# A change to a kernel

A Trainium2 kernel in raw Bass. Each change is traced through the code before it is run; then its result is given, and at the end why.

## The inputs

The reference program's inputs, by name, type and shape:

~~~text
L0_attn_x: float32 [4, 1024, 256]
L0_attn_W_kvd: float32 [256, 64]
L0_attn_b_kvd: float32 [64]
L0_attn_W_ku: float32 [64, 2048]
L0_attn_b_ku: float32 [2048]
L0_attn_W_vu: float32 [64, 2048]
L0_attn_b_vu: float32 [2048]
L0_attn_W_kr: float32 [64, 1024]
L0_attn_b_kr: float32 [1024]
L0_attn_W_qd: float32 [256, 192]
L0_attn_b_qd: float32 [192]
L0_attn_W_qu: float32 [192, 2048]
L0_attn_b_qu: float32 [2048]
L0_attn_W_qr: float32 [192, 1024]
L0_attn_b_qr: float32 [1024]
L0_attn_W_o: float32 [2048, 256]
L0_attn_b_o: float32 [256]
L0_ffn_weight: float32 [256, 256]
L0_ffn_bias: float32 [256]
~~~

## The kernel

This version passes the check below. Parts that the changes do not touch are left out, as marked.

~~~python
from contextlib import ExitStack
import numpy as np
import concourse.bass as bass
from concourse import mybir
F32 = mybir.dt.float32
F32R = mybir.dt.float32r
BF16 = mybir.dt.bfloat16
ACT = mybir.ActivationFunctionType
ALU = mybir.AluOpType
AX = mybir.AxisListType
ds = bass.ds
P = 128
NB, SEQ, HID = 4, 1024, 256
NH, HD, RD = 16, 128, 64
KVC, QC = 64, 192
NT = SEQ // P
HALF = SEQ // 2
PAIRS = NH // 2
SCALE = float(np.float32(1.0 / np.sqrt(HD + RD)))
EPS = 1e-5
MASKED = 1.0e30
LONG_SHORT = tuple((NT - 1 - n, n) for n in range(NT // 2))
BLOCKS = len(LONG_SHORT)
SCORE_ITEMS = 4
GROUPS = 5
assert all((long + 2) // 2 + (short + 2) // 2 == GROUPS for long, short in LONG_SHORT)
ROPE_K, QUERY_X, QUERY_Y = range(3)
PROJ_ITEMS = 3
PROJECTED_AFTER = {(0, 1): ROPE_K, (0, 3): QUERY_X, (1, 1): QUERY_Y}
LN_STEPS = 9
PHASE_ITEMS = 8
ROPE_OPS, HI_OPS = 10, 4
STEP_ITEMS = BLOCKS * SCORE_ITEMS + PROJ_ITEMS
BATCH_ITEMS = PHASE_ITEMS + PAIRS * STEP_ITEMS
assert BATCH_ITEMS % 2 == 0
WQ = 2 * 2 * P
WK = P
WP_COLS = 2 * WQ + 2 * WK
WV_COLS = 2 * 2 * HID
def build(nc, x, W_kvd, b_kvd, W_ku, b_ku, W_vu, b_vu, W_kr, b_kr, W_qd, b_qd, W_qu, b_qu, W_qr, b_qr,
          W_o, b_o, W_ffn, b_ffn, cos_t, sin_t, out):
    wp_dram = nc.dram_tensor("wp_scratch", (PAIRS, P, WP_COLS), F32R).ap()
    wv_dram = nc.dram_tensor("wv_scratch", (PAIRS, P, WV_COLS), F32R).ap()
    with ExitStack() as ctx:
        def sb(name, shape, dt=F32):
            return ctx.enter_context(nc.sbuf_tensor(name, shape, dt))
        T = dict(
            ident=sb("ident", [P, P]),
            ident_bf=sb("ident_bf", [P, P], BF16),
            mask_bf=sb("mask_bf", [P, P], BF16),
            cos_k=sb("cos_k", [P, SEQ]), sin_k=sb("sin_k", [P, SEQ]),
            scale_x=sb("scale_x", [P, SEQ]), scale_y=sb("scale_y", [P, SEQ]), sin_q=sb("sin_q", [P, SEQ]),
            w_down=sb("w_down", [P, 2, QC + KVC]), b_down=sb("b_down", [P, 2]),
            ffn_t=sb("ffn_t", [P, 2, HID]),
            bias_out=sb("bias_out", [P, HID]),
            bias_p=sb("bias_p", [P, PAIRS, 3]),
            wc=sb("wc", [P, 2, NH]), c0=sb("c0", [P, NH]),
# ... lines 58 to 61 left out
def prepare(nc, T, W_kvd, b_kvd, W_ku, b_ku, W_vu, b_vu, W_kr, b_kr, W_qd, b_qd, W_qu, b_qu, W_qr, b_qr,
            W_o, b_o, W_ffn, b_ffn, cos_t, sin_t, wp_dram, wv_dram):
    with ExitStack() as ctx:
        ctx.enter_context(nc.allow_non_contiguous_dma(reason="biases as columns: a few thousand elements, once"))
        def sb(name, shape, dt=F32):
            return ctx.enter_context(nc.sbuf_tensor(name, shape, dt))
        def sem(name):
            return ctx.enter_context(nc.semaphore(name))
        ident, ident_bf, mask_bf = T["ident"], T["ident_bf"], T["mask_bf"]
        bias_p, wc, c0 = T["bias_p"], T["wc"], T["c0"]
        qu = sb("qu", [P, 2, 2 * HD])
        ku = sb("ku", [P, 2 * HD])
        vu = sb("vu", [P, 2 * HD])
        wo = sb("wo", [P, 2, HID])
        qr = sb("qr", [P, 2, 2 * RD])
        kr = sb("kr", [P, 2 * RD])
        cols = sb("cols", [P, 3, 2])
        turned = sb("turned", [P, 2, 4 * P])
        bvu_wide = sb("bvu_wide", [P, 2, P])
        bprod = sb("bprod", [P, 2])
        ones = sb("ones", [P, P])
        wq_full = sb("wq_full", [P, 2, 2, P])
        wk_full = sb("wk_full", [P, P])
        wv_full = sb("wv_full", [P, 2, HID])
        wp_parts = sb("wp_parts", [P, WP_COLS], F32R)
        wv_parts = sb("wv_parts", [P, 2, 2, HID], F32R)
        ffn = sb("ffn", [P, 2, HID])
        alpha = sb("alpha", [P, 2])
        ffn_bin = sb("ffn_bin", [P, 2, HID])
        b_rows = sb("b_rows", [P, 2, HID])
        turn_ps = ctx.enter_context(nc.psum_tensor("turn_ps", [P, 2, 4 * P], F32))
        fold_ps = ctx.enter_context(nc.psum_tensor("fold_ps", [P, 2, 512], F32))
        bias_ps = ctx.enter_context(nc.psum_tensor("bias_ps", [P, 512], F32))
        ffn_ps = ctx.enter_context(nc.psum_tensor("ffn_ps", [P, 512], F32))
        const_loaded = sem("const_loaded")
        pair_loaded = sem("pair_loaded")
        ident_made = sem("ident_made")
        turned_ps_full = sem("turned_ps_full")
        turned_ready = sem("turned_ready")
        fold_full = sem("fold_full")
        wide_ready = sem("wide_ready")
        rope_cols = sem("rope_cols")
        wq_ready = sem("wq_ready")
        hi_ready = sem("hi_ready")
        parts_ready = sem("parts_ready")
        parts_stored = sem("parts_stored")
        ffn_step = sem("ffn_step")
        ffn_turned = sem("ffn_turned")
        dve_step = sem("dve_step")
        CONST_DMAS = 2 + 2 + 3 + 2 + 1 + 4
        PAIR_DMAS = 3 + 2 + 2 + 1 + 3 + 2 + 3
        block = ctx.enter_context(nc.Block())
        def halves(i):
            return slice(64 * i, 64 * i + 64)
        @block.sync
        def _(sp):
            with sp.Fori(0, PAIRS) as p:
                sp.wait_ge(parts_ready, p * 6)
                two_heads = ds(p * (2 * HD), 2 * HD)
                sp.dma_start(qu[:, 0, :], W_qu[0:P, two_heads]).then_inc(pair_loaded, 16)
                sp.dma_start(wo[:, :, :], W_o[ds(p * (2 * HD), 2 * HD), :].rearrange("(h p) n -> p h n", p=P)).then_inc(pair_loaded, 16)
                sp.dma_start(qr[:, 0, :], W_qr[0:P, ds(p * (2 * RD), 2 * RD)]).then_inc(pair_loaded, 16)
                for i in range(2):
                    sp.dma_start(qu[halves(i), 1, :], W_qu[P:QC, two_heads]).then_inc(pair_loaded, 16)
                    sp.dma_start(ku[halves(i), :], W_ku[:, two_heads]).then_inc(pair_loaded, 16)
                    sp.dma_start(vu[halves(i), :], W_vu[:, two_heads]).then_inc(pair_loaded, 16)
                    sp.dma_start(qr[halves(i), 1, :], W_qr[P:QC, ds(p * (2 * RD), 2 * RD)]).then_inc(pair_loaded, 16)
                    sp.dma_start(kr[halves(i), :], W_kr[:, ds(p * (2 * RD), 2 * RD)]).then_inc(pair_loaded, 16)
                for i, b in enumerate((b_qu, b_ku, b_vu)):
                    sp.dma_start(cols[:, i, :], b[ds(p * (2 * HD), 2 * HD)].rearrange("(h p) -> p h", p=P)).then_inc(pair_loaded, 16)
        @block.gpsimd
        def _(pool):
            def load(to, source):
                pool.dma_start(to, source).then_inc(const_loaded, 16)
            load(T["cos_k"][:, :], cos_t)
            load(T["sin_k"][:, :], sin_t)
            load(T["w_down"][:, :, 0:QC], W_qd.rearrange("(c p) n -> p c n", p=P))
            load(T["w_down"][:, :, QC:QC + KVC], W_kvd.rearrange("(c p) n -> p c n", p=P))
            column = lambda b: b.rearrange("(p a) -> p a", a=1)
            load(T["b_down"][:, 0:1], column(b_qd[0:P]))
            load(T["b_down"][0:64, 1:2], column(b_qd[P:QC]))
            load(T["b_down"][64:P, 1:2], column(b_kvd))
            load(b_rows[:, 0, :], b_o.partition_broadcast(P))
            load(b_rows[:, 1, :], b_ffn.partition_broadcast(P))
            load(ffn[:, :, :], W_ffn.rearrange("(c p) n -> p c n", p=P))
            bq = b_qr.rearrange("(p h d) -> h d p", h=2, d=RD)
            bk = b_kr.rearrange("(p h d) -> h d p", h=2, d=RD)
            for rows, head in ((slice(64, P), 0), (slice(0, 64), 1)):
                load(bias_p[rows, :, ROPE_K], bk[head])
                load(bias_p[rows, :, QUERY_X + head], bq[head])
            pool.memset(ident[:, :], 0.0).then_inc(ident_made, 1)
            pool.memset(mask_bf[:, :], 0.0).then_inc(ident_made, 1)
            pool.memset(ones[:, :], 1.0).then_inc(ident_made, 1)
            pool.wait_ge(ident_made, 3)
            pool.affine_select(out=ident[:, :], in_=ident[:, :], compare_op=ALU.not_equal, fill=1.0, base=0,
                               pattern=[[-1, P]], channel_multiplier=1).then_inc(ident_made, 1)
            pool.affine_select(out=mask_bf[:, :], in_=mask_bf[:, :], compare_op=ALU.is_ge, fill=MASKED, base=0,
                               pattern=[[-1, P]], channel_multiplier=1).then_inc(ident_made, 1)
            pool.wait_ge(ident_made, 5)
            pool.tensor_copy(ident_bf[:, :], ident[:, :]).then_inc(ident_made, 1)
        @block.tensor
        def _(pe):
            pe.wait_ge(ident_made, 6)
            with pe.Fori(0, PAIRS) as p:
                pe.wait_ge(pair_loaded, p * (16 * PAIR_DMAS) + 16 * PAIR_DMAS)
                for h in range(2):
                    pe.transpose(turn_ps[:, h, 0:P], qu[:, 0, h * P:(h + 1) * P], ident[:, :])
                    pe.transpose(turn_ps[:, h, P:2 * P], qu[:, 1, h * P:(h + 1) * P], ident[:, :])
                    pe.transpose(turn_ps[:, h, 2 * P:3 * P], ku[:, h * P:(h + 1) * P], ident[:, :])
                    pe.transpose(turn_ps[:, h, 3 * P:4 * P], vu[:, h * P:(h + 1) * P], ident[:, :]).then_inc(turned_ps_full, 1)
                pe.wait_ge(wide_ready, p * 2 + 2)
                pe.wait_ge(parts_ready, p * 6)
                for h in range(2):
                    pe.wait_ge(turned_ready, p * 2 + h + 1)
                    w = turned[:, h, :]
                    qa, qb, kk, vv = (w[:, i * P:(i + 1) * P] for i in range(4))
                    f = fold_ps[:, h, :]
                    pe.matmul(f[:, 0:64], qa, kk[:, 0:64], start=True, stop=True)
                    pe.matmul(f[:, 64:128], qb, kk[:, 0:64], start=True, stop=True)
                    pe.matmul(f[:, 128:129], qa, cols[:, 1, h:h + 1], start=True, stop=True)
                    pe.matmul(f[:, 129:130], qb, cols[:, 1, h:h + 1], start=True, stop=True)
                    pe.matmul(f[:, 130:131], kk, cols[:, 0, h:h + 1], start=True, stop=True)
                    pe.matmul(f[:, 131:132], ones[:, :], bprod[:, h:h + 1], start=True, stop=True)
                    pe.matmul(f[:, 256:512], vv, wo[:, h, :], start=True, stop=True).then_inc(fold_full, 1)
                for h in range(2):
                    mm = pe.matmul(bias_ps[:, 0:HID], bvu_wide[:, h, :], wo[:, h, :], start=(h == 0), stop=(h == 1))
                mm.then_inc(fold_full, 1)
            pe.wait_ge(ffn_step, 6)
            for o in range(2):
                for i in range(2):
                    mm = pe.transpose(ffn_ps[:, i * HID + o * P:i * HID + (o + 1) * P], ffn_bin[:, o, i * P:(i + 1) * P], ident[:, :])
            mm.then_inc(ffn_turned, 1)
        @block.scalar
        def _(act):
            with act.Fori(0, PAIRS) as p:
                for h in range(2):
                    act.wait_ge(turned_ps_full, p * 2 + h + 1)
                    act.activation(turned[:, h, :], turn_ps[:, h, :], ACT.Identity).then_inc(turned_ready, 1)
                act.wait_ge(parts_ready, p * 6)
                act.activation(wq_full[:, 0, :, 64:P], qr[:, :, 0:RD], ACT.Identity)
                act.activation(wq_full[:, 1, :, 0:64], qr[:, :, RD:2 * RD], ACT.Identity)
                act.activation(wk_full[:, 64:P], kr[:, 0:RD], ACT.Identity)
                act.activation(wk_full[:, 0:64], kr[:, RD:2 * RD], ACT.Identity).then_inc(rope_cols, 1)
                act.wait_ge(wq_ready, p * 2 + 2)
                act.wait_ge(rope_cols, p + 1)
                act.wait_ge(parts_stored, p * 32)
                act.activation(wp_parts[:, 0:WQ], wq_flat(wq_full), ACT.Identity).then_inc(hi_ready, 1)
                act.activation(wp_parts[:, 2 * WQ:2 * WQ + WK], wk_full[:, :], ACT.Identity).then_inc(hi_ready, 1)
                act.activation(wv_parts[:, :, 0, :], wv_full[:, :, :], ACT.Identity).then_inc(hi_ready, 1)
                act.wait_ge(hi_ready, p * 3 + 3)
                act.wait_ge(parts_ready, p * 6 + 6)
                act.dma_start(wp_dram[ds(p, 1)].rearrange("a p c -> p (a c)").bitcast(F32), wp_parts[:, :].bitcast(F32)).then_inc(parts_stored, 16)
                act.dma_start(wv_dram[ds(p, 1)].rearrange("a p c -> p (a c)").bitcast(F32),
                              wv_parts[:, :, :, :].rearrange("p a b c -> p (a b c)").bitcast(F32)).then_inc(parts_stored, 16)
            act.wait_ge(parts_stored, PAIRS * 32)
        @block.vector
        def _(dve):
            dve.wait_ge(const_loaded, 16 * CONST_DMAS)
            dve.tensor_reduce(alpha[:, :], ffn[:, :, :], AX.X, ALU.add, apply_absolute_value=True).then_inc(ffn_step, 1)
            dve.tensor_scalar(ffn_bin[:, :, :], ffn[:, :, :], 0.0, 2.0, ALU.is_ge, ALU.mult).then_inc(ffn_step, 1)
            dve.wait_ge(ffn_step, 2)
            dve.tensor_scalar(alpha[:, :], alpha[:, :], 1.0 / HID, None, ALU.mult).then_inc(ffn_step, 1)
            dve.wait_ge(ffn_step, 3)
            for o in range(2):
                last = dve.tensor_scalar(ffn_bin[:, o, :], ffn_bin[:, o, :], 1.0, alpha[:, o:o + 1], ALU.subtract, ALU.mult)
            last.then_inc(ffn_step, 1)
            dve.wait_ge(ffn_step, 4)
            dve.tensor_tensor(ffn_bin[:, :, :], ffn_bin[:, :, :], ffn[:, :, :], ALU.subtract).then_inc(ffn_step, 1)
            dve.wait_ge(ffn_step, 5)
            dve.tensor_tensor(ffn_bin[:, :, :], ffn_bin[:, :, :], ffn[:, :, :], ALU.add).then_inc(ffn_step, 1)
            for scale_t, content, rope in ((T["scale_x"], slice(0, 64), slice(64, P)), (T["scale_y"], slice(64, P), slice(0, 64))):
                dve.memset(scale_t[content, :], -SCALE)
                dve.tensor_scalar(scale_t[rope, :], T["cos_k"][rope, :], -SCALE, None, ALU.mult)
            dve.tensor_scalar(T["sin_q"][:, :], T["sin_k"][:, :], -SCALE, None, ALU.mult)
            dve.tensor_tensor(T["bias_out"][:, :], b_rows[:, 0, :], b_rows[:, 1, :], ALU.add).then_inc(dve_step, 1)
            with dve.Fori(0, PAIRS) as p:
                dve.wait_ge(pair_loaded, p * (16 * PAIR_DMAS) + 16 * PAIR_DMAS)
                dve.tensor_copy(bvu_wide[:, :, :], cols[:, 2, :].unsqueeze(2).to_broadcast([P, 2, P])).then_inc(wide_ready, 1)
                dve.tensor_tensor(bprod[:, :], cols[:, 0, :], cols[:, 1, :], ALU.mult).then_inc(wide_ready, 1)
                dve.wait_ge(rope_cols, p + 1)
                for h in range(2):
                    dve.wait_ge(fold_full, p * 3 + h + 1)
                    f = fold_ps[:, h, :]
                    to = 64 * h
                    dve.tensor_copy(wq_full[:, h, :, to:to + 64], f[:, 0:128].rearrange("p (b c) -> p b c", b=2))
                    dve.tensor_copy(bias_p[to:to + 64, ds(p, 1), QUERY_X + h], f[to:to + 64, 130:131])
                    dve.tensor_scalar(wc[:, :, ds(p * 2 + h, 1)], f[:, 128:130].rearrange("p (b c) -> p b c", b=2), SCALE, None, ALU.mult)
                    dve.tensor_scalar(c0[:, ds(p * 2 + h, 1)], f[:, 131:132], SCALE, None, ALU.mult)
                    dve.tensor_copy(wv_full[:, h, :], f[:, 256:512]).then_inc(wq_ready, 1)
                dve.wait_ge(fold_full, p * 3 + 3)
                dve.wait_ge(dve_step, p + 1)
                dve.tensor_tensor(T["bias_out"][:, :], bias_ps[:, 0:HID], T["bias_out"][:, :], ALU.add).then_inc(dve_step, 1)
                dve.wait_ge(hi_ready, p * 3 + 3)
                hi = wp_parts[:, :].bitcast(F32)
                dve.tensor_tensor(wp_parts[:, WQ:2 * WQ], wq_flat(wq_full), hi[:, 0:WQ], ALU.subtract).then_inc(parts_ready, 2)
                dve.tensor_tensor(wp_parts[:, 2 * WQ + WK:], wk_full[:, :], hi[:, 2 * WQ:2 * WQ + WK], ALU.subtract).then_inc(parts_ready, 2)
                dve.tensor_tensor(wv_parts[:, :, 1, :], wv_full[:, :, :], wv_parts[:, :, 0, :].bitcast(F32), ALU.subtract).then_inc(parts_ready, 2)
            dve.wait_ge(ffn_turned, 1)
            dve.tensor_copy(T["ffn_t"][:, :, :].rearrange("p a c -> p (a c)"), ffn_ps[:, :]).then_inc(ffn_step, 1)
def wq_flat(w):
    return w[:, :, :, :].rearrange("p a b c -> p (a b c)")
def layer(nc, T, x, wp_dram, wv_dram, out):
    with ExitStack() as ctx:
        def sb(name, shape, dt=F32):
            return ctx.enter_context(nc.sbuf_tensor(name, shape, dt))
        def sem(name):
            return ctx.enter_context(nc.semaphore(name))
        ident, ident_bf, mask_bf = T["ident"], T["ident_bf"], T["mask_bf"]
        w_down, b_down, bias_p = T["w_down"], T["b_down"], T["bias_p"]
# ... lines 271 to 286 left out
        swapped, k_rope, q_x, q_y = (sb(n, [P, SEQ]) for n in ("swapped", "k_rope", "q_x", "q_y"))
# ... lines 288 to 294 left out
        ring = [ctx.enter_context(nc.psum_tensor(f"ring{i}", [P, SEQ], F32)) for i in range(2)]
        turn = [ctx.enter_context(nc.psum_tensor(f"turn{i}", [P, 512], F32)) for i in range(2)]
        u_ps = ctx.enter_context(nc.psum_tensor("u_ps", [P, 512], F32))
        o_ps = ctx.enter_context(nc.psum_tensor("o_ps", [P, 2, HID], F32))
# ... lines 299 to 306 left out
        swap_done, rope_step, hi_step, k_lo_ready = sem("swap_done"), sem("rope_step"), sem("hi_step"), sem("k_lo_ready")
        min_ready = sem("min_ready")
        exp_ready = sem("exp_ready")
        turn_full, turned_hi, turned_ready = sem("turn_full"), sem("turned_hi"), sem("turned_ready")
# ... lines 311 to 313 left out
        SPREAD_DMAS = 4 + 8
        SWAP_DMAS = 4
        def projected(n, x, last):
            return None if last and n >= BLOCKS else PROJECTED_AFTER.get((n % BLOCKS, x))
# ... lines 318 to 325 left out
        RING_ITEMS = {last: ring_items(last) for last in (False, True)}
        def item_of(n, x, last):
            return RING_ITEMS[last].index((n, x))
        def item_of_projection(step, k, last):
            return RING_ITEMS[last].index((step, k, None))
        def groups_of(n):
            return [(w, qt, kt, min(2, qt + 1 - kt)) for w, qt in enumerate(LONG_SHORT[n % BLOCKS])
                    for kt in range(0, qt + 1, 2)]
        def probs_of(n, w, h):
            long, short = LONG_SHORT[n % BLOCKS]
            return probs[n % 2][h][:, (long + 1) * P * w:][:, 0:((long, short)[w] + 1) * P]
        class At:
            def __init__(self, b, j):
                self.item = b * BATCH_ITEMS + j * (2 * STEP_ITEMS) + FIRST
                self.step = b * PAIRS + j * 2
                self.pair = j * 2
                self.block = b * (PAIRS * BLOCKS) + j * (2 * BLOCKS)
        FIRST = PHASE_ITEMS + PROJ_ITEMS
        def slot_of(i):
            return (FIRST + i) % 2
        @block.sync
        def _(sp):
            def swap(evacuations, m, which):
                sp.wait_ge(evacuated, evacuations)
                if which == 1:
                    sp.wait_ge(rope_step, m * ROPE_OPS + 3)
                for rows, source in ((0, k_rope if which == 0 else q_y), (64, k_rope if which == 0 else q_x)):
                    for a, b in ((rows, rows + 32), (rows + 32, rows)):
                        sp.dma_start(swapped[a:a + 32, :], source[b:b + 32, :]).then_inc(swap_done, 16)
            def load_wp(pair, projected):
                sp.wait_ge(ring_full, projected)
                sp.dma_start(wp[:, :].bitcast(F32), wp_dram[ds(pair, 1)].rearrange("a p c -> p (a c)").bitcast(F32)).then_inc(wp_loaded, 16)
            def load_wv(pair, slot, blocks_done):
                sp.wait_ge(acc_ready, blocks_done * 2)
                sp.dma_start(wv[slot][:, :, :, :].rearrange("p a b c -> p (a b c)").bitcast(F32),
                             wv_dram[ds(pair, 1)].rearrange("a p c -> p (a c)").bitcast(F32)).then_inc(wv_loaded, 16)
            def step(at, slot, last=False):
                m = at.step + slot + 1
                swap(m * PROJ_ITEMS + 1, m, 0)
                swap(m * PROJ_ITEMS + PROJ_ITEMS, m, 1)
                if not last:
                    load_wp(at.pair + slot + 2, at.item + slot * STEP_ITEMS + item_of_projection(0, QUERY_Y, False) + 1)
                load_wv(at.pair + slot + 1, 1 - slot, at.block + slot * BLOCKS)
            with sp.Fori(0, NB) as b:
                at = At(b, 0)
                load_wp(0, b * BATCH_ITEMS + 1)
                load_wv(0, 0, at.block)
                sp.wait_ge(down_hi, b * 2 + 2)
                sp.wait_ge(down_lo, b * 2 + 2)
                for rows, part in ((slice(0, 64), qb_kv_hi), (slice(64, P), qb_kv_lo)):
                    sp.dma_start(qb_stack[rows, :].bitcast(F32), part[0:64, :].bitcast(F32)).then_inc(spread, 16)
                    sp.dma_start(kv_stack[rows, :].bitcast(F32), part[64:P, :].bitcast(F32)).then_inc(spread, 16)
                for s in range(2):
                    for keys, part in ((k_hi[s], qb_kv_hi), (k_lo[s], qb_kv_lo)):
                        sp.dma_start(keys[0][0:64, :].bitcast(F32), part[64:P, :].bitcast(F32)).then_inc(spread, 16)
                        sp.dma_start(keys[1][64:P, :].bitcast(F32), part[64:P, :].bitcast(F32)).then_inc(spread, 16)
                m = b * PAIRS
                swap(m * PROJ_ITEMS + 1, m, 0)
                swap(m * PROJ_ITEMS + PROJ_ITEMS, m, 1)
                load_wp(1, b * BATCH_ITEMS + FIRST)
                with sp.Fori(0, PAIRS // 2 - 1) as j:
                    step(At(b, j), 0)
                    step(At(b, j), 1)
                step(At(b, PAIRS // 2 - 1), 0, last=True)
                sp.wait_ge(acc_ready, (at.block + PAIRS * BLOCKS) * 2)
                sp.dma_start(out[ds(b, 1)].rearrange("a (t p) d -> p (a t) d", p=P), acc[:, :, :]).then_inc(stored, 16)
            sp.wait_ge(stored, 16 * NB)
        @block.gpsimd
        def _(pool):
            def rope(b, k, slot):
                m = b * PAIRS + k
                done = [m * ROPE_OPS]
                def step(to, a, b, op, *waits):
                    pool.wait_ge(rope_step, done[0])
                    for semaphore, value in waits:
                        pool.wait_ge(semaphore, value)
                    pool.tensor_tensor(to, a, b, op).then_inc(rope_step, 1)
                    done[0] = done[0] + 1
                swaps = m * (32 * SWAP_DMAS)
                all_ = (slice(None), slice(None))
                step(k_rope[all_], k_rope[all_], T["cos_k"][all_], ALU.mult, (swap_done, swaps + 16 * SWAP_DMAS))
                step(swapped[all_], swapped[all_], T["sin_k"][all_], ALU.mult)
                step(k_rope[all_], k_rope[all_], swapped[all_], ALU.add)
                step(q_x[all_], q_x[all_], T["scale_x"][all_], ALU.mult, (swap_done, swaps + 32 * SWAP_DMAS))
                step(q_y[all_], q_y[all_], T["scale_y"][all_], ALU.mult)
                step(swapped[all_], swapped[all_], T["sin_q"][all_], ALU.mult)
                for q, rows in ((q_x, slice(64, P)), (q_y, slice(0, 64))):
                    step(q[rows, :], q[rows, :], swapped[rows, :], ALU.add)
                for h, q in ((0, q_x), (1, q_y)):
                    step(q_lo[slot][h][all_], q[all_], q_hi[slot][h][:, :].bitcast(F32), ALU.subtract,
                         (hi_step, m * HI_OPS + 3 + h))
            with pool.Fori(0, NB) as b:
                pool.wait_ge(x_free, b * 2)
                pool.dma_start(x_sb[:, :, :], x[ds(b, 1)].rearrange("a (t p) d -> p (a t) d", p=P)).then_inc(x_loaded, 16)
                pool.wait_ge(xn_ready, b + 1)
                for t in range(NT):
                    pool.tensor_tensor(x_sb[:, t, :], x_sb[:, t, :], T["bias_out"][:, :], ALU.add).then_inc(residual_ready, 1)
                rope(b, 0, 0)
                with pool.Fori(0, PAIRS // 2 - 1) as j:
                    rope(b, j * 2 + 1, 1)
                    rope(b, j * 2 + 2, 0)
                rope(b, PAIRS - 1, 1)
        @block.scalar
        def _(act):
            def evacuate(k, pair, item, slot_ring):
                act.wait_ge(ring_full, item + 1)
                act.activation((k_rope, q_x, q_y)[k][:, :], ring[slot_ring][:, :], ACT.Identity,
                               bias=bias_p[:, ds(pair, 1), k]).then_inc(evacuated, 1)
            def high_keys(m, slot):
                act.wait_ge(rope_step, m * ROPE_OPS + 3)
                for h, rows in ((1, slice(0, 64)), (0, slice(64, P))):
                    act.activation(k_hi[slot][h][rows, :], k_rope[rows, :], ACT.Identity).then_inc(hi_step, 1)
            def high_queries(m, h, slot):
                act.wait_ge(rope_step, m * ROPE_OPS + 7 + h)
                act.activation(q_hi[slot][h][:, :], (q_x, q_y)[h][:, :], ACT.Identity).then_inc(hi_step, 1)
            def exponent(at, n, x):
                h, w = divmod(x, 2)
# ... lines 443 to 447 left out
            def turned_high(at, n, g):
                width, r = groups_of(n)[g][3] * 2 * P, n * GROUPS + g
                act.wait_ge(turn_full, (at.block + n) * GROUPS + g + 1)
                act.activation(probs_hi[:, r % 4, 0:width], turn[r % 2][:, 0:width], ACT.Identity).then_inc(turned_hi, 1)
            def u_high(at, n, w):
                act.wait_ge(u_full, (at.block + n) * 2 + w + 1)
                act.activation(u_hi[w][:, :], u_ps[:, 0:2 * P], ACT.Identity).then_inc(u_hi_ready, 1)
            def double_step(at, first=False, last=False):
                for n in range(2 * BLOCKS + (1 if last else 0)):
# ... lines 457 to 523 left out
            def turned_low(at, n, g):
                width, r = groups_of(n)[g][3] * 2 * P, n * GROUPS + g
                dve.wait_ge(turned_hi, (at.block + n) * GROUPS + g + 1)
                dve.tensor_tensor(probs_lo[:, r % 4, 0:width], turn[r % 2][:, 0:width],
                                  probs_hi[:, r % 4, 0:width].bitcast(F32), ALU.subtract).then_inc(turned_ready, 1)
            def u_low(at, n, w):
                dve.wait_ge(u_hi_ready, (at.block + n) * 2 + w + 1)
                dve.tensor_tensor(u_lo[w][:, :], u_ps[:, 0:2 * P], u_hi[w][:, :].bitcast(F32), ALU.subtract).then_inc(u_ready, 1)
# ... lines 532 to 542 left out
            def low_keys(m, slot):
                for h, rows in ((1, slice(0, 64)), (0, slice(64, P))):
                    dve.wait_ge(hi_step, m * HI_OPS + 2 - h)
                    dve.tensor_tensor(k_lo[slot][h][rows, :], k_rope[rows, :], k_hi[slot][h][rows, :].bitcast(F32),
                                      ALU.subtract).then_inc(k_lo_ready, 1)
# ... lines 548 to 731 left out
            def head_ready(step, h):
                pe.wait_ge(rope_step, step * ROPE_OPS + ROPE_OPS - 1 + h)
                pe.wait_ge(hi_step, step * HI_OPS + HI_OPS - 1 + h)
                pe.wait_ge(k_lo_ready, step * 2 + 2)
# ... lines 736 to 818 left out
_INS = ["L0_attn_x", "L0_attn_W_kvd", "L0_attn_b_kvd", "L0_attn_W_ku", "L0_attn_b_ku", "L0_attn_W_vu", "L0_attn_b_vu",
# ... lines 820 to 825 left out
    cos, sin = np.cos(angle), np.sin(angle)
    return np.concatenate([cos] * 4, 0), np.concatenate([-sin, sin, -sin, sin], 0)
def kernel(**inputs):
# ... lines 829 to 832 left out
    cos_t, sin_t = rope_tables()
    given = [(name, inputs[name]) for name in _INS] + [("cos", cos_t), ("sin", sin_t)]
    for name, a in given:
        a = np.ascontiguousarray(a)
        arrays[f"in_{name}"] = a
        args.append(nc.dram_tensor(f"in_{name}", a.shape, mybir.dt.from_np(a.dtype), kind="ExternalInput").ap())
    out = nc.dram_tensor("out_0", (NB, SEQ, HID), F32, kind="ExternalOutput").ap()
# ... lines 840 to 843 left out
~~~

## The check

Each version is built for the chip and then run in the instruction-level simulator with its race detector on. The run must end, and the outputs must be finite and agree with the reference within bounds. A version can fail by a data race, a semaphore race, a deadlock, NaN or inf, wrong values, a read of memory that it has not written, or a refusal by the build. The simulator fills memory that was never written with NaN and refuses most reads of bytes that still belong to an earlier tile.

## Change 1, to the kernel above

~~~diff
--- before.py
+++ after.py
@@ -48,8 +48,7 @@
             ident=sb("ident", [P, P]),
             ident_bf=sb("ident_bf", [P, P], BF16),
             mask_bf=sb("mask_bf", [P, P], BF16),
-            cos_k=sb("cos_k", [P, SEQ]), sin_k=sb("sin_k", [P, SEQ]),
-            scale_x=sb("scale_x", [P, SEQ]), scale_y=sb("scale_y", [P, SEQ]), sin_q=sb("sin_q", [P, SEQ]),
+            cos=sb("cos", [P, SEQ]), sin=sb("sin", [P, SEQ]),
             w_down=sb("w_down", [P, 2, QC + KVC]), b_down=sb("b_down", [P, 2]),
             ffn_t=sb("ffn_t", [P, 2, HID]),
             bias_out=sb("bias_out", [P, HID]),
@@ -69,86 +68,72 @@
             return ctx.enter_context(nc.semaphore(name))
         ident, ident_bf, mask_bf = T["ident"], T["ident_bf"], T["mask_bf"]
         bias_p, wc, c0 = T["bias_p"], T["wc"], T["c0"]
-        qu = sb("qu", [P, 2, 2 * HD])
-        ku = sb("ku", [P, 2 * HD])
-        vu = sb("vu", [P, 2 * HD])
-        wo = sb("wo", [P, 2, HID])
-        qr = sb("qr", [P, 2, 2 * RD])
-        kr = sb("kr", [P, 2 * RD])
-        cols = sb("cols", [P, 3, 2])
-        turned = sb("turned", [P, 2, 4 * P])
-        bvu_wide = sb("bvu_wide", [P, 2, P])
-        bprod = sb("bprod", [P, 2])
+        wo = sb("wo", [P, NH, HID])
+        qr = sb("qr", [P, 2, NH * RD])
+        kr = sb("kr", [P, NH * RD])
+        cols = sb("cols", [P, 3, NH])
+        bvu_wide = sb("bvu_wide", [P, NH, P])
+        bprod = sb("bprod", [P, NH])
         ones = sb("ones", [P, P])
-        wq_full = sb("wq_full", [P, 2, 2, P])
-        wk_full = sb("wk_full", [P, P])
-        wv_full = sb("wv_full", [P, 2, HID])
-        wp_parts = sb("wp_parts", [P, WP_COLS], F32R)
-        wv_parts = sb("wv_parts", [P, 2, 2, HID], F32R)
+        qu_a, qu_b = sb("qu_a", [P, 4 * HD]), sb("qu_b", [64, 4 * HD])
+        ku, vu = sb("ku", [64, 4 * HD]), sb("vu", [64, 4 * HD])
+        QA, QB, VU, KU = (slice(i * P, (i + 1) * P) for i in range(4))
+        KU_BKU = slice(3 * P + 64, 4 * P + 1)
+        turned = [sb(f"turned{i}", [P, 2, 4 * P + 1]) for i in range(2)]
+        wq_full = [sb(f"wq_full{i}", [P, 2, 2, P]) for i in range(2)]
+        wk_full = [sb(f"wk_full{i}", [P, P]) for i in range(2)]
+        wv_full = [sb(f"wv_full{i}", [P, 2, HID]) for i in range(2)]
+        wp_parts = [sb(f"wp_parts{i}", [P, WP_COLS], F32R) for i in range(2)]
+        wv_parts = [sb(f"wv_parts{i}", [P, 2, 2, HID], F32R) for i in range(2)]
         ffn = sb("ffn", [P, 2, HID])
         alpha = sb("alpha", [P, 2])
         ffn_bin = sb("ffn_bin", [P, 2, HID])
         b_rows = sb("b_rows", [P, 2, HID])
-        turn_ps = ctx.enter_context(nc.psum_tensor("turn_ps", [P, 2, 4 * P], F32))
+        turn_ps = [ctx.enter_context(nc.psum_tensor(f"turn_ps{i}", [P, 2, 4 * P], F32)) for i in range(2)]
         fold_ps = ctx.enter_context(nc.psum_tensor("fold_ps", [P, 2, 512], F32))
         bias_ps = ctx.enter_context(nc.psum_tensor("bias_ps", [P, 512], F32))
         ffn_ps = ctx.enter_context(nc.psum_tensor("ffn_ps", [P, 512], F32))
-        const_loaded = sem("const_loaded")
-        pair_loaded = sem("pair_loaded")
+        const_loaded, whole_loaded, turn_loaded = sem("const_loaded"), sem("whole_loaded"), sem("turn_loaded")
         ident_made = sem("ident_made")
-        turned_ps_full = sem("turned_ps_full")
-        turned_ready = sem("turned_ready")
+        wide_ready = sem("wide_ready")
+        turned_ps_full, turned_ready = sem("turned_ps_full"), sem("turned_ready")
         fold_full = sem("fold_full")
-        wide_ready = sem("wide_ready")
         rope_cols = sem("rope_cols")
-        wq_ready = sem("wq_ready")
-        hi_ready = sem("hi_ready")
-        parts_ready = sem("parts_ready")
+        folded = sem("folded")
+        hi_ready, lo_ready = sem("hi_ready"), sem("lo_ready")
         parts_stored = sem("parts_stored")
-        ffn_step = sem("ffn_step")
-        ffn_turned = sem("ffn_turned")
-        dve_step = sem("dve_step")
+        ffn_step, ffn_turned = sem("ffn_step"), sem("ffn_turned")
+        bias_step = sem("bias_step")
         CONST_DMAS = 2 + 2 + 3 + 2 + 1 + 4
-        PAIR_DMAS = 3 + 2 + 2 + 1 + 3 + 2 + 3
+        WHOLE_DMAS = 3 + 3 + 2 + 1
+        TURN_DMAS = 4
+        TURNS = PAIRS // 2
+        AHEAD = 2
         block = ctx.enter_context(nc.Block())
-        def halves(i):
-            return slice(64 * i, 64 * i + 64)
         @block.sync
         def _(sp):
-            with sp.Fori(0, PAIRS) as p:
-                sp.wait_ge(parts_ready, p * 6)
-                two_heads = ds(p * (2 * HD), 2 * HD)
-                sp.dma_start(qu[:, 0, :], W_qu[0:P, two_heads]).then_inc(pair_loaded, 16)
-                sp.dma_start(wo[:, :, :], W_o[ds(p * (2 * HD), 2 * HD), :].rearrange("(h p) n -> p h n", p=P)).then_inc(pair_loaded, 16)
-                sp.dma_start(qr[:, 0, :], W_qr[0:P, ds(p * (2 * RD), 2 * RD)]).then_inc(pair_loaded, 16)
+            def load(turn):
+                heads = ds(turn * (4 * HD), 4 * HD)
+                for to, source in ((qu_a, W_qu[0:P, heads]), (qu_b, W_qu[P:QC, heads]), (ku, W_ku[:, heads]), (vu, W_vu[:, heads])):
+                    sp.dma_start(to[:, :], source).then_inc(turn_loaded, 16)
+            def store(p, i):
+                sp.wait_ge(hi_ready, p * 3 + 3)
+                sp.wait_ge(lo_ready, p * 3 + (3 + 3 * AHEAD))
+                sp.dma_start(wp_dram[ds(p, 1)].rearrange("a p c -> p (a c)").bitcast(F32), wp_parts[i][:, :].bitcast(F32)).then_inc(parts_stored, 16)
+                sp.dma_start(wv_dram[ds(p, 1)].rearrange("a p c -> p (a c)").bitcast(F32),
+                             wv_parts[i][:, :, :, :].rearrange("p a b c -> p (a b c)").bitcast(F32)).then_inc(parts_stored, 16)
+            sp.sem_inc(parts_stored, 32 * AHEAD)
+            load(0)
+            with sp.Fori(0, TURNS - 1) as g:
+                sp.wait_ge(turned_ps_full, g * 4 + 4)
+                load(g + 1)
                 for i in range(2):
-                    sp.dma_start(qu[halves(i), 1, :], W_qu[P:QC, two_heads]).then_inc(pair_loaded, 16)
-                    sp.dma_start(ku[halves(i), :], W_ku[:, two_heads]).then_inc(pair_loaded, 16)
-                    sp.dma_start(vu[halves(i), :], W_vu[:, two_heads]).then_inc(pair_loaded, 16)
-                    sp.dma_start(qr[halves(i), 1, :], W_qr[P:QC, ds(p * (2 * RD), 2 * RD)]).then_inc(pair_loaded, 16)
-                    sp.dma_start(kr[halves(i), :], W_kr[:, ds(p * (2 * RD), 2 * RD)]).then_inc(pair_loaded, 16)
-                for i, b in enumerate((b_qu, b_ku, b_vu)):
-                    sp.dma_start(cols[:, i, :], b[ds(p * (2 * HD), 2 * HD)].rearrange("(h p) -> p h", p=P)).then_inc(pair_loaded, 16)
+                    store(g * 2 + i, i)
+            for i in range(2):
+                store(PAIRS - 2 + i, i)
+            sp.wait_ge(parts_stored, (PAIRS + AHEAD) * 32)
         @block.gpsimd
         def _(pool):
-            def load(to, source):
-                pool.dma_start(to, source).then_inc(const_loaded, 16)
-            load(T["cos_k"][:, :], cos_t)
-            load(T["sin_k"][:, :], sin_t)
-            load(T["w_down"][:, :, 0:QC], W_qd.rearrange("(c p) n -> p c n", p=P))
-            load(T["w_down"][:, :, QC:QC + KVC], W_kvd.rearrange("(c p) n -> p c n", p=P))
-            column = lambda b: b.rearrange("(p a) -> p a", a=1)
-            load(T["b_down"][:, 0:1], column(b_qd[0:P]))
-            load(T["b_down"][0:64, 1:2], column(b_qd[P:QC]))
-            load(T["b_down"][64:P, 1:2], column(b_kvd))
-            load(b_rows[:, 0, :], b_o.partition_broadcast(P))
-            load(b_rows[:, 1, :], b_ffn.partition_broadcast(P))
-            load(ffn[:, :, :], W_ffn.rearrange("(c p) n -> p c n", p=P))
-            bq = b_qr.rearrange("(p h d) -> h d p", h=2, d=RD)
-            bk = b_kr.rearrange("(p h d) -> h d p", h=2, d=RD)
-            for rows, head in ((slice(64, P), 0), (slice(0, 64), 1)):
-                load(bias_p[rows, :, ROPE_K], bk[head])
-                load(bias_p[rows, :, QUERY_X + head], bq[head])
             pool.memset(ident[:, :], 0.0).then_inc(ident_made, 1)
             pool.memset(mask_bf[:, :], 0.0).then_inc(ident_made, 1)
             pool.memset(ones[:, :], 1.0).then_inc(ident_made, 1)
@@ -159,33 +144,59 @@
                                pattern=[[-1, P]], channel_multiplier=1).then_inc(ident_made, 1)
             pool.wait_ge(ident_made, 5)
             pool.tensor_copy(ident_bf[:, :], ident[:, :]).then_inc(ident_made, 1)
+            def load(to, source):
+                pool.dma_start(to, source).then_inc(const_loaded, 16)
+            load(b_rows[:, 0, :], b_o.partition_broadcast(P))
+            load(b_rows[:, 1, :], b_ffn.partition_broadcast(P))
+            load(ffn[:, :, :], W_ffn.rearrange("(c p) n -> p c n", p=P))
+            bq = b_qr.rearrange("(p h d) -> h d p", h=2, d=RD)
+            bk = b_kr.rearrange("(p h d) -> h d p", h=2, d=RD)
+            for rows, head in ((slice(64, P), 0), (slice(0, 64), 1)):
+                load(bias_p[rows, :, ROPE_K], bk[head])
+                load(bias_p[rows, :, QUERY_X + head], bq[head])
+            load(T["cos"][:, :], cos_t)
+            load(T["sin"][:, :], sin_t)
+            load(T["w_down"][:, :, 0:QC], W_qd.rearrange("(c p) n -> p c n", p=P))
+            load(T["w_down"][:, :, QC:QC + KVC], W_kvd.rearrange("(c p) n -> p c n", p=P))
+            column = lambda b: b.rearrange("(p a) -> p a", a=1)
+            load(T["b_down"][:, 0:1], column(b_qd[0:P]))
+            load(T["b_down"][0:64, 1:2], column(b_qd[P:QC]))
+            load(T["b_down"][64:P, 1:2], column(b_kvd))
         @block.tensor
         def _(pe):
-            pe.wait_ge(ident_made, 6)
-            with pe.Fori(0, PAIRS) as p:
-                pe.wait_ge(pair_loaded, p * (16 * PAIR_DMAS) + 16 * PAIR_DMAS)
+            def turn(i, g):
                 for h in range(2):
-                    pe.transpose(turn_ps[:, h, 0:P], qu[:, 0, h * P:(h + 1) * P], ident[:, :])
-                    pe.transpose(turn_ps[:, h, P:2 * P], qu[:, 1, h * P:(h + 1) * P], ident[:, :])
-                    pe.transpose(turn_ps[:, h, 2 * P:3 * P], ku[:, h * P:(h + 1) * P], ident[:, :])
-                    pe.transpose(turn_ps[:, h, 3 * P:4 * P], vu[:, h * P:(h + 1) * P], ident[:, :]).then_inc(turned_ps_full, 1)
-                pe.wait_ge(wide_ready, p * 2 + 2)
-                pe.wait_ge(parts_ready, p * 6)
+                    columns = slice((i * 2 + h) * HD, (i * 2 + h + 1) * HD)
+                    to = turn_ps[i][:, h, :]
+                    if h == 0 and i == 0:
+                        pe.wait_ge(turn_loaded, g * (16 * TURN_DMAS) + 16 * TURN_DMAS)
+                    pe.transpose(to[:, QA], qu_a[:, columns], ident[:, :])
+                    for half in range(2):
+                        for where, raw in ((QB, qu_b), (VU, vu), (KU, ku)):
+                            mm = pe.transpose(to[:, where][:, half * 64:half * 64 + 64], raw[:, columns], ident[0:64, 0:64])
+                    mm.then_inc(turned_ps_full, 1)
+            def fold(i, p):
                 for h in range(2):
                     pe.wait_ge(turned_ready, p * 2 + h + 1)
-                    w = turned[:, h, :]
-                    qa, qb, kk, vv = (w[:, i * P:(i + 1) * P] for i in range(4))
-                    f = fold_ps[:, h, :]
-                    pe.matmul(f[:, 0:64], qa, kk[:, 0:64], start=True, stop=True)
-                    pe.matmul(f[:, 64:128], qb, kk[:, 0:64], start=True, stop=True)
-                    pe.matmul(f[:, 128:129], qa, cols[:, 1, h:h + 1], start=True, stop=True)
-                    pe.matmul(f[:, 129:130], qb, cols[:, 1, h:h + 1], start=True, stop=True)
-                    pe.matmul(f[:, 130:131], kk, cols[:, 0, h:h + 1], start=True, stop=True)
-                    pe.matmul(f[:, 131:132], ones[:, :], bprod[:, h:h + 1], start=True, stop=True)
-                    pe.matmul(f[:, 256:512], vv, wo[:, h, :], start=True, stop=True).then_inc(fold_full, 1)
-                for h in range(2):
-                    mm = pe.matmul(bias_ps[:, 0:HID], bvu_wide[:, h, :], wo[:, h, :], start=(h == 0), stop=(h == 1))
-                mm.then_inc(fold_full, 1)
+                    pe.wait_ge(folded, p * 2 + (h - 1 + 2 * AHEAD))
+                    w, f = turned[i][:, h, :], fold_ps[:, h, :]
+                    pe.matmul(f[:, 0:65], w[:, QA], w[:, KU_BKU], start=True, stop=True)
+                    pe.matmul(f[:, 65:130], w[:, QB], w[:, KU_BKU], start=True, stop=True)
+                    pe.matmul(f[:, 130:131], w[:, KU], cols[:, 0, ds(p * 2 + h, 1)], start=True, stop=True)
+                    pe.matmul(f[:, 131:132], ones[:, :], bprod[:, ds(p * 2 + h, 1)], start=True, stop=True)
+                    pe.matmul(f[:, 256:512], w[:, VU], wo[:, ds(p * 2 + h, 1), :].rearrange("p a c -> p (a c)"),
+                              start=True, stop=True).then_inc(fold_full, 1)
+            pe.wait_ge(ident_made, 6)
+            with pe.Fori(0, TURNS) as g:
+                turn(0, g)
+                turn(1, g)
+                pe.wait_ge(whole_loaded, 16 * WHOLE_DMAS)
+                pe.wait_ge(wide_ready, 2)
+                fold(0, g * 2)
+                fold(1, g * 2 + 1)
+            for h in range(NH):
+                mm = pe.matmul(bias_ps[:, 0:HID], bvu_wide[:, h, :], wo[:, h, :], start=(h == 0), stop=(h == NH - 1))
+            mm.then_inc(fold_full, 1)
             pe.wait_ge(ffn_step, 6)
             for o in range(2):
                 for i in range(2):
@@ -193,29 +204,67 @@
             mm.then_inc(ffn_turned, 1)
         @block.scalar
         def _(act):
-            with act.Fori(0, PAIRS) as p:
-                for h in range(2):
-                    act.wait_ge(turned_ps_full, p * 2 + h + 1)
-                    act.activation(turned[:, h, :], turn_ps[:, h, :], ACT.Identity).then_inc(turned_ready, 1)
-                act.wait_ge(parts_ready, p * 6)
-                act.activation(wq_full[:, 0, :, 64:P], qr[:, :, 0:RD], ACT.Identity)
-                act.activation(wq_full[:, 1, :, 0:64], qr[:, :, RD:2 * RD], ACT.Identity)
-                act.activation(wk_full[:, 64:P], kr[:, 0:RD], ACT.Identity)
-                act.activation(wk_full[:, 0:64], kr[:, RD:2 * RD], ACT.Identity).then_inc(rope_cols, 1)
-                act.wait_ge(wq_ready, p * 2 + 2)
-                act.wait_ge(rope_cols, p + 1)
-                act.wait_ge(parts_stored, p * 32)
-                act.activation(wp_parts[:, 0:WQ], wq_flat(wq_full), ACT.Identity).then_inc(hi_ready, 1)
-                act.activation(wp_parts[:, 2 * WQ:2 * WQ + WK], wk_full[:, :], ACT.Identity).then_inc(hi_ready, 1)
-                act.activation(wv_parts[:, :, 0, :], wv_full[:, :, :], ACT.Identity).then_inc(hi_ready, 1)
-                act.wait_ge(hi_ready, p * 3 + 3)
-                act.wait_ge(parts_ready, p * 6 + 6)
-                act.dma_start(wp_dram[ds(p, 1)].rearrange("a p c -> p (a c)").bitcast(F32), wp_parts[:, :].bitcast(F32)).then_inc(parts_stored, 16)
-                act.dma_start(wv_dram[ds(p, 1)].rearrange("a p c -> p (a c)").bitcast(F32),
-                              wv_parts[:, :, :, :].rearrange("p a b c -> p (a b c)").bitcast(F32)).then_inc(parts_stored, 16)
-            act.wait_ge(parts_stored, PAIRS * 32)
+            def load(to, source):
+                act.dma_start(to, source).then_inc(whole_loaded, 16)
+            for i, b in enumerate((b_qu, b_ku, b_vu)):
+                load(cols[:, i, :], b.rearrange("(h p) -> p h", p=P))
+            load(wo[:, :, :], W_o.rearrange("(h p) n -> p h n", p=P))
+            load(qr[:, 0, :], W_qr[0:P, :])
+            for rows in (slice(0, 64), slice(64, P)):
+                load(qr[rows, 1, :], W_qr[P:QC, :])
+                load(kr[rows, :], W_kr)
+            act.wait_ge(whole_loaded, 16 * WHOLE_DMAS)
+            with act.Fori(0, TURNS) as g:
+                for i in range(2):
+                    p = g * 2 + i
+                    for h in range(2):
+                        act.wait_ge(turned_ps_full, p * 2 + h + 1)
+                        act.activation(turned[i][:, h, 4 * P:4 * P + 1], cols[:, 1, ds(p * 2 + h, 1)], ACT.Identity)
+                        act.activation(turned[i][:, h, 0:4 * P], turn_ps[i][:, h, :], ACT.Identity).then_inc(turned_ready, 1)
+                for i in range(2):
+                    p = g * 2 + i
+                    act.wait_ge(lo_ready, p * 3 + (3 * AHEAD - 3))
+                    for h in range(2):
+                        other = slice(64 - 64 * h, P - 64 * h)
+                        columns = ds((p * 2 + h) * RD, RD)
+                        act.activation(wq_full[i][:, h, :, other], qr[:, :, columns], ACT.Identity, scale=-SCALE)
+                        last = act.activation(wk_full[i][:, other], kr[:, columns], ACT.Identity)
+                    last.then_inc(rope_cols, 1)
+                for i in range(2):
+                    p = g * 2 + i
+                    act.wait_ge(folded, p * 2 + (2 + 2 * AHEAD))
+                    act.wait_ge(rope_cols, p + 1)
+                    act.wait_ge(parts_stored, p * 32 + (32 * AHEAD - 32))
+                    act.activation(wp_parts[i][:, 0:WQ], wq_flat(wq_full[i]), ACT.Identity).then_inc(hi_ready, 1)
+                    act.activation(wp_parts[i][:, 2 * WQ:2 * WQ + WK], wk_full[i][:, :], ACT.Identity).then_inc(hi_ready, 1)
+                    act.activation(wv_parts[i][:, :, 0, :], wv_full[i][:, :, :], ACT.Identity).then_inc(hi_ready, 1)
         @block.vector
         def _(dve):
+            dve.sem_inc(folded, 2 * AHEAD)
+            dve.sem_inc(lo_ready, 3 * AHEAD)
+            dve.wait_ge(whole_loaded, 16 * WHOLE_DMAS)
+            dve.tensor_tensor(bprod[:, :], cols[:, 0, :], cols[:, 1, :], ALU.mult).then_inc(wide_ready, 1)
+            dve.tensor_copy(bvu_wide[:, :, :], cols[:, 2, :].unsqueeze(2).to_broadcast([P, NH, P])).then_inc(wide_ready, 1)
+            with dve.Fori(0, TURNS) as g:
+                for i in range(2):
+                    p = g * 2 + i
+                    dve.wait_ge(rope_cols, p + 1)
+                    for h in range(2):
+                        dve.wait_ge(fold_full, p * 2 + h + 1)
+                        f, to = fold_ps[:, h, :], slice(64 * h, 64 * h + 64)
+                        chunks = f[:, 0:130].rearrange("p (b c) -> p b c", b=2)
+                        dve.tensor_scalar(wq_full[i][:, h, :, to], chunks[:, :, 0:64], -SCALE, None, ALU.mult)
+                        dve.tensor_scalar(bias_p[to, ds(p, 1), QUERY_X + h], f[to, 130:131], -SCALE, None, ALU.mult)
+                        dve.tensor_scalar(wc[:, :, ds(p * 2 + h, 1)], chunks[:, :, 64:65], SCALE, None, ALU.mult)
+                        dve.tensor_scalar(c0[:, ds(p * 2 + h, 1)], f[:, 131:132], SCALE, None, ALU.mult)
+                        dve.tensor_copy(wv_full[i][:, h, :], f[:, 256:512]).then_inc(folded, 1)
+                for i in range(2):
+                    p = g * 2 + i
+                    dve.wait_ge(hi_ready, p * 3 + 3)
+                    hi = wp_parts[i][:, :].bitcast(F32)
+                    dve.tensor_tensor(wp_parts[i][:, WQ:2 * WQ], wq_flat(wq_full[i]), hi[:, 0:WQ], ALU.subtract).then_inc(lo_ready, 1)
+                    dve.tensor_tensor(wp_parts[i][:, 2 * WQ + WK:], wk_full[i][:, :], hi[:, 2 * WQ:2 * WQ + WK], ALU.subtract).then_inc(lo_ready, 1)
+                    dve.tensor_tensor(wv_parts[i][:, :, 1, :], wv_full[i][:, :, :], wv_parts[i][:, :, 0, :].bitcast(F32), ALU.subtract).then_inc(lo_ready, 1)
             dve.wait_ge(const_loaded, 16 * CONST_DMAS)
             dve.tensor_reduce(alpha[:, :], ffn[:, :, :], AX.X, ALU.add, apply_absolute_value=True).then_inc(ffn_step, 1)
             dve.tensor_scalar(ffn_bin[:, :, :], ffn[:, :, :], 0.0, 2.0, ALU.is_ge, ALU.mult).then_inc(ffn_step, 1)
@@ -229,33 +278,12 @@
             dve.tensor_tensor(ffn_bin[:, :, :], ffn_bin[:, :, :], ffn[:, :, :], ALU.subtract).then_inc(ffn_step, 1)
             dve.wait_ge(ffn_step, 5)
             dve.tensor_tensor(ffn_bin[:, :, :], ffn_bin[:, :, :], ffn[:, :, :], ALU.add).then_inc(ffn_step, 1)
-            for scale_t, content, rope in ((T["scale_x"], slice(0, 64), slice(64, P)), (T["scale_y"], slice(64, P), slice(0, 64))):
-                dve.memset(scale_t[content, :], -SCALE)
-                dve.tensor_scalar(scale_t[rope, :], T["cos_k"][rope, :], -SCALE, None, ALU.mult)
-            dve.tensor_scalar(T["sin_q"][:, :], T["sin_k"][:, :], -SCALE, None, ALU.mult)
-            dve.tensor_tensor(T["bias_out"][:, :], b_rows[:, 0, :], b_rows[:, 1, :], ALU.add).then_inc(dve_step, 1)
-            with dve.Fori(0, PAIRS) as p:
-                dve.wait_ge(pair_loaded, p * (16 * PAIR_DMAS) + 16 * PAIR_DMAS)
-                dve.tensor_copy(bvu_wide[:, :, :], cols[:, 2, :].unsqueeze(2).to_broadcast([P, 2, P])).then_inc(wide_ready, 1)
-                dve.tensor_tensor(bprod[:, :], cols[:, 0, :], cols[:, 1, :], ALU.mult).then_inc(wide_ready, 1)
-                dve.wait_ge(rope_cols, p + 1)
-                for h in range(2):
-                    dve.wait_ge(fold_full, p * 3 + h + 1)
-                    f = fold_ps[:, h, :]
-                    to = 64 * h
-                    dve.tensor_copy(wq_full[:, h, :, to:to + 64], f[:, 0:128].rearrange("p (b c) -> p b c", b=2))
-                    dve.tensor_copy(bias_p[to:to + 64, ds(p, 1), QUERY_X + h], f[to:to + 64, 130:131])
-                    dve.tensor_scalar(wc[:, :, ds(p * 2 + h, 1)], f[:, 128:130].rearrange("p (b c) -> p b c", b=2), SCALE, None, ALU.mult)
-                    dve.tensor_scalar(c0[:, ds(p * 2 + h, 1)], f[:, 131:132], SCALE, None, ALU.mult)
-                    dve.tensor_copy(wv_full[:, h, :], f[:, 256:512]).then_inc(wq_ready, 1)
-                dve.wait_ge(fold_full, p * 3 + 3)
-                dve.wait_ge(dve_step, p + 1)
-                dve.tensor_tensor(T["bias_out"][:, :], bias_ps[:, 0:HID], T["bias_out"][:, :], ALU.add).then_inc(dve_step, 1)
-                dve.wait_ge(hi_ready, p * 3 + 3)
-                hi = wp_parts[:, :].bitcast(F32)
-                dve.tensor_tensor(wp_parts[:, WQ:2 * WQ], wq_flat(wq_full), hi[:, 0:WQ], ALU.subtract).then_inc(parts_ready, 2)
-                dve.tensor_tensor(wp_parts[:, 2 * WQ + WK:], wk_full[:, :], hi[:, 2 * WQ:2 * WQ + WK], ALU.subtract).then_inc(parts_ready, 2)
-                dve.tensor_tensor(wv_parts[:, :, 1, :], wv_full[:, :, :], wv_parts[:, :, 0, :].bitcast(F32), ALU.subtract).then_inc(parts_ready, 2)
+            for rows, k in ((slice(64, P), QUERY_X), (slice(0, 64), QUERY_Y)):
+                dve.tensor_scalar(bias_p[rows, :, k], bias_p[rows, :, k], -SCALE, None, ALU.mult)
+            dve.tensor_tensor(T["bias_out"][:, :], b_rows[:, 0, :], b_rows[:, 1, :], ALU.add).then_inc(bias_step, 1)
+            dve.wait_ge(fold_full, 2 * PAIRS + 1)
+            dve.wait_ge(bias_step, 1)
+            dve.tensor_tensor(T["bias_out"][:, :], bias_ps[:, 0:HID], T["bias_out"][:, :], ALU.add).then_inc(bias_step, 1)
             dve.wait_ge(ffn_turned, 1)
             dve.tensor_copy(T["ffn_t"][:, :, :].rearrange("p a c -> p (a c)"), ffn_ps[:, :]).then_inc(ffn_step, 1)
 def wq_flat(w):
@@ -403,12 +431,12 @@
                     done[0] = done[0] + 1
                 swaps = m * (32 * SWAP_DMAS)
                 all_ = (slice(None), slice(None))
-                step(k_rope[all_], k_rope[all_], T["cos_k"][all_], ALU.mult, (swap_done, swaps + 16 * SWAP_DMAS))
-                step(swapped[all_], swapped[all_], T["sin_k"][all_], ALU.mult)
+                step(k_rope[all_], k_rope[all_], T["cos"][all_], ALU.mult, (swap_done, swaps + 16 * SWAP_DMAS))
+                step(swapped[all_], swapped[all_], T["sin"][all_], ALU.mult)
                 step(k_rope[all_], k_rope[all_], swapped[all_], ALU.add)
-                step(q_x[all_], q_x[all_], T["scale_x"][all_], ALU.mult, (swap_done, swaps + 32 * SWAP_DMAS))
-                step(q_y[all_], q_y[all_], T["scale_y"][all_], ALU.mult)
-                step(swapped[all_], swapped[all_], T["sin_q"][all_], ALU.mult)
+                step(q_x[64:P, :], q_x[64:P, :], T["cos"][64:P, :], ALU.mult, (swap_done, swaps + 32 * SWAP_DMAS))
+                step(q_y[0:64, :], q_y[0:64, :], T["cos"][0:64, :], ALU.mult)
+                step(swapped[all_], swapped[all_], T["sin"][all_], ALU.mult)
                 for q, rows in ((q_x, slice(64, P)), (q_y, slice(0, 64))):
                     step(q[rows, :], q[rows, :], swapped[rows, :], ALU.add)
                 for h, q in ((0, q_x), (1, q_y)):
~~~

### Trace

1. Hunks in diff order.
- T: `cos_k, sin_k, scale_x, scale_y, sin_q` become `cos, sin`.
- prepare buffers: `wo, qr, kr, cols, bvu_wide, bprod` hold all heads. `turned, wq_full, wk_full, wv_full, wp_parts, wv_parts, turn_ps` become pairs of buffers. `qu_a, qu_b, ku, vu` are new.
- Semaphores: `whole_loaded, turn_loaded, folded, lo_ready, bias_step` are new, and AHEAD = 2.
- sync: turn loads, the stores moved from ACT, and `sp.sem_inc(parts_stored, 64)`.
- gpsimd: the constant loads come after the identity work.
- tensor: `turn`, `fold`, and one `bias_ps` group at the end.
- scalar: whole loads, the extra column of `turned`, scaled rope columns, high parts.
- vector: preloads by `sem_inc`, the fold loop first, the FFN and biases after it.
- rope: rows are narrowed, with the scale already in the weights.

2. Space. PSUM: `turn_ps` takes 2 x 2 banks, `fold_ps` 2, `bias_ps` 1 and `ffn_ps` 1, which makes 8 of 8. SBUF in prepare is near 86 KiB (`wo` 16, `qr` 8, `kr` 4, `bvu_wide` 8, `wp_parts` 10, `wv_parts` 8, `turned` about 8, the raw weights 8, the rest small), and T loses three 4 KiB tables. Both fit.

3. DMA counts. Whole: 3 `cols` + 1 `wo` + 1 `qr` + 4 in the rows loop = 9 = `3 + 3 + 2 + 1`. Turn: 4. Constants: 2 + 1 + 4 + 2 + 2 + 3 = 14 = CONST_DMAS. All agree.

4. Shapes of the fold. A [64, 128] input transposed with `ident[0:64, 0:64]` gives [128, 64], written twice, so QB, VU and KU keep the duplicated halves. `KU_BKU` is columns 448 to 512 inclusive: 64 of ku and the b_ku column at 512. Then `f[:, 0:65]` and `f[:, 65:130]` view as [P, 2, 65]. Columns 0 to 63 feed `wq_full`, and column 64 feeds `wc` as [P, 2, 1]. Columns 130, 131 and 256:512 do not overlap them. Each matmul group is closed before the next, so clearing the bank's bits loses no sum.

5. Is the extra column of `turned` ready? ACT writes it after `whole_loaded`, just before the wide activation that increments `turned_ready`. ScalarE is strict FIFO, and PE waits `p * 2 + h + 1`. At g=1 ACT overwrites `turned[0]` after `turned_ps_full` 5. That increment comes from a PE transpose behind all folds of g=0, and PE matmuls complete in program order.

6. Reuse of `turn_ps[i]`: the fold of g waits `turned_ready` for all four entries before the transposes of g+1. Raw weights: `load(g + 1)` waits `turned_ps_full` g*4+4, which follows all of their readers. `turn_loaded` never has two groups in flight, since that count itself needs the earlier group's wait.

7. `folded` starts at 4. PE waits 2p+h+3: for (0,0) 3, for (0,1) 4, for (1,0) 5 (the DVE is done with (0,0)), for (7,1) 18. This is exactly the previous user of bank h. ACT waits 2p+6: p=0 6, p=7 20 = 4+16. `lo_ready` starts at 6. ACT waits 3p+3: 3, 6, then 9 at p=2 (lo of pair 0). SP waits 3p+9: 9 at p=0, 30 = 6+24 at p=7. These counts hold.

8. Is there a cycle? In one trip ACT copies four turns, writes rope columns needing only the previous trip's `lo_ready`, then waits `folded`. The DVE folds both pairs before any lo step, needing `rope_cols` and `fold_full`. PE needs `turned_ready` and `folded`. SP loads g+1 before its stores. Last trip: three loop trips on SP, then stores 6 and 7; the final wait 10*32 = 320 = 64+256. No cycle appears.

9. `parts_stored`. Each store issues two DMAs of 16 each from SP, with no wait between store(2g) and store(2g+1). ACT waits `p * 32 + 32` before overwriting `wp_parts[i]`.
- p=0: 32, met by the preload of 64.
- p=1: 64, met by the preload.
- p=2: 96, meant to be the preload plus both DMAs of store(0), because `wp_parts[0]` and `wv_parts[0]` are about to be rewritten.

Can store(1) be in flight by then? ACT at p=2 has passed `folded` 10, which the DVE gives only after its lo steps of pair 1. So hi_ready 6 and lo_ready 12 hold, and SP is free to have issued store(1).

The 96 can then be 64 + 32 made up of single engines' increments from both stores, with store(0)'s wv DMA still reading `wv_parts[0]` on another engine. It is partial engine completions that mix in this way.

10. Does something else close step 9? Both stores are on one SP queue. The Trainium skill's DMA page says that completion is not FIFO per issuing engine, and that two DMAs in flight on one semaphore can pass the earlier one's threshold: one semaphore per in-flight slot. The removed code had ACT issue one pair's stores and wait `p * 32` for all of them before the next. That exclusivity is gone. PE, DVE and `turned_ps_full` do not wait for stores.

At p=3 the threshold 128 has the same weakness against store(2), which needs only hi and lo of pair 2. Whether the detector takes one queue's DMAs as ordered is not shown.

11. The preload also leaves `parts_stored` at 64 at its first DMA. The same page asks for a dedicated semaphore at 0 on first DMA use. The increment is ahead of the DMAs on SP, so the arithmetic is right; a refusal is not established.

12. `bias_p`: the DVE now writes it before `const_loaded`. DVE targets are rows 0:64 of QUERY_X and rows 64:128 of QUERY_Y. DMA targets are ROPE_K in all rows, rows 64:128 of QUERY_X and rows 0:64 of QUERY_Y. The elements are disjoint. The later `-SCALE` on the loaded halves follows `const_loaded`.

13. Values. Content and rope weights both carry -SCALE, and so do both halves of the query biases, so `q_x` and `q_y` leave evacuation scaled and rope needs plain cos and sin. `wc` and `c0` keep +SCALE as before. Each rope still has 10 increments, so the waits on 3, 7+h and 9+h hold. Content rows are now written by ACT alone. Their readers are ordered by evacuated, swap DMA, `swap_done` and `rope_step`. Evacuation waits in `double_step` are left out, but the q_lo reads keep their place.

14. Tail: `bias_ps` is read after `fold_full` 17 = 16+1. `bias_step` orders the two writes of `bias_out`. `ffn_ps` is read after `ffn_turned`.

15. Weighing. Arithmetic, space and the handshakes other than the stores' close. The one open fault is the shared `parts_stored` count at p=2, met by increments of different stores. The forecast is a semaphore race, softened by the possibility that the detector treats one queue's DMAs as finishing in order.

Verdict before the run: it fails with a semaphore race (chance of passing: 44 in 100).

### Result

The version failed with a semaphore race.

~~~text
SemaphoreRace: Activation (I-454) waits for semaphore $112 parts_stored >= 96, which can be met by SP (I-95) (incremented it to 80), SP (I-100) (incremented it to 96) and also by SP (I-115) (incremented it to 112), SP (I-120) (incremented it to 128): on hardware the wait may pass after either.
~~~

## Trying a fix

Steps 9 and 10 found this fault. Activation's wait for 96 is p=2; I-95 and I-100 are the two DMAs of `store(0)` (80, 96 over the preload of 64), and I-115 and I-120 are those of `store(1)` (112, 128). Each buffer needs its own count.

~~~diff
--- before.py
+++ after.py
@@ -102,5 +102,5 @@
         folded = sem("folded")
         hi_ready, lo_ready = sem("hi_ready"), sem("lo_ready")
-        parts_stored = sem("parts_stored")
+        parts_stored = [sem(f"parts_stored{i}") for i in range(2)]
         ffn_step, ffn_turned = sem("ffn_step"), sem("ffn_turned")
         bias_step = sem("bias_step")
@@ -120,8 +120,7 @@
                 sp.wait_ge(hi_ready, p * 3 + 3)
                 sp.wait_ge(lo_ready, p * 3 + (3 + 3 * AHEAD))
-                sp.dma_start(wp_dram[ds(p, 1)].rearrange("a p c -> p (a c)").bitcast(F32), wp_parts[i][:, :].bitcast(F32)).then_inc(parts_stored, 16)
+                sp.dma_start(wp_dram[ds(p, 1)].rearrange("a p c -> p (a c)").bitcast(F32), wp_parts[i][:, :].bitcast(F32)).then_inc(parts_stored[i], 16)
                 sp.dma_start(wv_dram[ds(p, 1)].rearrange("a p c -> p (a c)").bitcast(F32),
-                             wv_parts[i][:, :, :, :].rearrange("p a b c -> p (a b c)").bitcast(F32)).then_inc(parts_stored, 16)
-            sp.sem_inc(parts_stored, 32 * AHEAD)
+                             wv_parts[i][:, :, :, :].rearrange("p a b c -> p (a b c)").bitcast(F32)).then_inc(parts_stored[i], 16)
             load(0)
             with sp.Fori(0, TURNS - 1) as g:
@@ -132,5 +131,6 @@
             for i in range(2):
                 store(PAIRS - 2 + i, i)
-            sp.wait_ge(parts_stored, (PAIRS + AHEAD) * 32)
+            for i in range(2):
+                sp.wait_ge(parts_stored[i], TURNS * 32)
         @block.gpsimd
         def _(pool):
@@ -235,5 +235,5 @@
                     act.wait_ge(folded, p * 2 + (2 + 2 * AHEAD))
                     act.wait_ge(rope_cols, p + 1)
-                    act.wait_ge(parts_stored, p * 32 + (32 * AHEAD - 32))
+                    act.wait_ge(parts_stored[i], g * 32)
                     act.activation(wp_parts[i][:, 0:WQ], wq_flat(wq_full[i]), ACT.Identity).then_inc(hi_ready, 1)
                     act.activation(wp_parts[i][:, 2 * WQ:2 * WQ + WK], wk_full[i][:, :], ACT.Identity).then_inc(hi_ready, 1)
~~~

ACT's wait for `g * 32` on slot i now needs both DMAs of every earlier store from that slot. The slot's next store follows `hi_ready`, hence the wait, so no uncounted increment can meet it. At g=0 the wait is for 0, so no preload is needed; each slot ends at 4 * 32 = 128. One more semaphore is used. The other handshakes recount cleanly; a value or ordering fault in the left-out lines, hidden so far, is the main risk. Chance of passing: 87 in 100.

The patched version passed the check.

The pass confirms one count per buffer for the stores; the patched version was not run on a chip. The patch cures the fault, and the stores of the two buffers may still overlap. It gives up only the preload of `parts_stored`, which a wait for 0 at g=0 makes needless. No run tested that removal apart from the split. The forecast's risk in the left-out lines did not show in this run.

## Why change 1 failed

The deciding rule is on the Trainium skill's DMA page: completion is not FIFO per issuing engine, and with two DMAs in flight on one semaphore the later one's increments can fill the earlier one's count; the page advises one semaphore per in-flight slot. A chip could store overwritten parts to DRAM (not run). In the old kernel ACT waited for all earlier stores before it issued more, with `act.wait_ge(parts_stored, p * 32)`, so no later store could supply a missing count.

The trace in hindsight. Step 9 decided it, and its finding on the count holds. Its words "no wait between store(2g) and store(2g+1)" are too broad: the second `store` first waits for `hi_ready` and `lo_ready`. What is missing is a wait for the DMAs of the first store. Step 1 calls `ku` and `vu` new, though the old kernel had both names with other shapes. Step 10's doubt, whether one queue's DMAs count as finishing in order, is settled for the checker as far as this wait goes: it does not order these DMAs' increments of `parts_stored`. Its further weakness at p=3 was not reported, and the patched version lacks it. Step 11's doubt, a semaphore that is not 0 at its first DMA, brought no refusal in the failing run. The patched version has no such preload, so its pass says nothing more on that. Step 13 left the evacuation waits in `double_step` unseen; nothing in the verdict rested on them.

To carry over. When a change lets stores of two alternating buffers be in flight together, check for each reuse wait whether the other buffer's DMAs can supply the missing counts of a shared semaphore. One semaphore per buffer, with the wait asking for every DMA issued on it so far, closes it.
